# A change to a kernel

A Trainium2 kernel in raw Bass. Each change is traced through the code before it is run; then its result is given, and at the end why.

## The inputs

The reference program's inputs, by name, type and shape:

~~~text
x: float32 [8, 256, 256]
ctx_768: float32 [8, 256, 192]
mask_BxS2_if1: int32 [8, 256]
L0_xattn_Wq: float32 [256, 2048]
L0_xattn_Wk: float32 [192, 2048]
L0_xattn_Wv: float32 [192, 2048]
L0_xattn_Wo: float32 [2048, 256]
L0_xattn_gamma: float32 [256]
L0_xattn_beta: float32 [256]
~~~

## The kernel

This version passes the check below. Parts that the changes do not touch are left out, as marked.

~~~python
from contextlib import ExitStack
import numpy as np
import concourse.bass as bass
from concourse import mybir
F32 = mybir.dt.float32
F32R = mybir.dt.float32r
I32 = mybir.dt.int32
ALU = mybir.AluOpType
ACT = mybir.ActivationFunctionType
P = 128
B = 8
S = 256
KV = 256
H = 8
D = 256
DI = 256
DL = 192
EPS = 1e-5
SCALE = 1.0 / D ** 0.5
UP = DL - P
PAIRS = H // 2
STEPS = B * PAIRS
QT = S // P
KT = KV // P
IT = DI // P
DT = D // P
PW = 2 * P + 2 * UP
MASKED = -3.0e38
LAG = 2
SQ = 32
SQUARES = KV // SQ
ROWS = P // SQ
def attention_kernel(nc, xT, x, ctxT, ctx, mask, wqT, wkT, wvT, wo, gamma, beta, out, scratch):
    es = ExitStack()
    with es:
        def sb(name, shape, dt=F32):
            return es.enter_context(nc.sbuf_tensor(name, shape, dt))
        def bank(name, shape):
            return es.enter_context(nc.psum_tensor(name, shape, F32))
        def sem(name):
            return es.enter_context(nc.semaphore(name))
# ... lines 42 to 45 left out
        A_hi = sb("A_hi", [P, IT, PAIRS * PW], F32R)
        A_lo = sb("A_lo", [P, IT, PAIRS * PW], F32R)
        CL_hi = sb("CL_hi", [P, H, DI], F32R)
        CL_lo = sb("CL_lo", [P, H, DI], F32R)
        CU_hi = sb("CU_hi", [P, PAIRS, DI], F32R)
        CU_lo = sb("CU_lo", [P, PAIRS, DI], F32R)
        gamma_sb = sb("gamma_sb", [P, DI])
        beta_sb = sb("beta_sb", [P, DI])
        ident = sb("ident", [P, P])
        eps_col = sb("eps_col", [P, QT])
        power_col = sb("power_col", [P, QT])
        xT_raw = sb("xT_raw", [P, IT, S])
        xT_hi = sb("xT_hi", [P, IT, S], F32R)
        xT_lo = sb("xT_lo", [P, IT, S], F32R)
# ... lines 60 to 63 left out
        ctxL_hi = sb("ctxL_hi", [P, KT, P], F32R)
# ... lines 65 to 69 left out
        x_res = sb("x_res", [P, QT, DI])
        gL_hi = sb("gL_hi", [P, 2, S], F32R)
        gL_lo = sb("gL_lo", [P, 2, S], F32R)
        gU = sb("gU", [P, 2, S], F32R)
# ... lines 74 to 80 left out
        pT_hi = sb("pT_hi", [P, KT, 2, S], F32R)
        pT_lo = sb("pT_lo", [P, KT, 2, S], F32R)
        tL_hi = sb("tL_hi", [P, 2, S], F32R)
        tL_lo = sb("tL_lo", [P, 2, S], F32R)
        tU_small = sb("tU_small", [P, S])
        tU = sb("tU", [P, S])
        tU_hi = sb("tU_hi", [P, S], F32R)
        tU_lo = sb("tU_lo", [P, S], F32R)
        y = sb("y", [P, QT, DI])
        y_scaled = sb("y_scaled", [P, QT, DI])
        y_out = sb("y_out", [P, QT, DI])
        stats = sb("stats", [P, QT, 6])
        mean_var = sb("mean_var", [P, QT, 2])
        var_eps = sb("var_eps", [P, QT])
        rstd = sb("rstd", [P, QT])
        score_bank = [bank("score_bank0", [P, QT, KV]), bank("score_bank1", [P, QT, KV])]
        tL_bank = bank("tL_bank", [P, 2, S])
        tU_bank = bank("tU_bank", [P, 2, S])
        gL_bank = bank("gL_bank", [P, 2, S])
        gU_bank = bank("gU_bank", [P, 2, S])
        out_bank = bank("out_bank", [P, QT, DI])
        spare_bank = bank("spare_bank", [P, 2, S])
        fold_banks = [spare_bank, out_bank, tL_bank, tU_bank]
        pT_banks = {STEPS - 2: [gL_bank, gU_bank], STEPS - 1: score_bank}
        q_head_in = [sem(f"q_head_in{h}") for h in range(2)]
        q_weights_in = [sem(f"q_weights_in{j}") for j in range(PAIRS)]
        o_weights_in = [sem(f"o_weights_in{j}") for j in range(PAIRS)]
        affine_in = sem("affine_in")
        xT_in = sem("xT_in")
        ctxT_in = sem("ctxT_in")
        ctx_in = sem("ctx_in")
        mask_in = sem("mask_in")
        x_res_in = sem("x_res_in")
        out_stored = sem("out_stored")
# ... lines 115 to 141 left out
        pT_hi_done = sem("pT_hi_done")
        pT_split = sem("pT_split")
        t_product = sem("t_product")
        t_hi_done = sem("t_hi_done")
        tU_small_done = sem("tU_small_done")
        tU_summed = sem("tU_summed")
        t_split = sem("t_split")
        out_product = sem("out_product")
        out_bank_read = sem("out_bank_read")
        stats_done = sem("stats_done")
        mean_done = sem("mean_done")
        var_eps_done = sem("var_eps_done")
        rstd_done = sem("rstd_done")
        y_scaled_done = sem("y_scaled_done")
        y_out_done = sem("y_out_done")
        waits_passed = sem("waits_passed")
        block = es.enter_context(nc.Block())
        def batch_of(src, b):
            if isinstance(b, int):
                return src[b]
            return src[bass.ds(b, 1)].rearrange("o p a c -> p (o a) c")
        @block.sync
        def _(sp):
            def load_xT(b):
                sp.dma_start(xT_raw[:], batch_of(xT, b)).then_inc(xT_in, 16)
            def load_ctxT(b):
                sp.dma_start(ctxT_raw[:], batch_of(ctxT, b)).then_inc(ctxT_in, 16)
            def load_ctx(b):
                sp.dma_start(ctx_raw[:], batch_of(ctx, b)).then_inc(ctx_in, 16)
            def load_x_res(b):
                sp.dma_start(x_res[:], batch_of(x, b)).then_inc(x_res_in, 16)
            def load_mask(b):
                src = mask[b:b + 1] if isinstance(b, int) else mask[bass.ds(b, 1)]
                sp.dma_start(mask_raw[:], src.broadcast_to((P, KV))).then_inc(mask_in, 16)
            def store_out(b):
                sp.wait_ge(y_out_done, QT * b + QT)
                sp.dma_start(batch_of(out, b), y_out[:]).then_inc(out_stored, 16)
            sp.sem_inc(out_stored, 16)
            for j in range(PAIRS):
                if j > 0:
                    tiles = slice(2 * j * DT, 2 * (j + 1) * DT)
                    sp.dma_start(wk_raw[:, tiles], wkT[:, tiles]).then_inc(q_weights_in[j], 16)
                    sp.dma_start(wq_raw[:, tiles], wqT[:, tiles]).then_inc(q_weights_in[j], 16)
                else:
                    for h in range(2):
                        tiles = slice(h * DT, (h + 1) * DT)
                        sp.dma_start(wk_raw[:, tiles], wkT[:, tiles]).then_inc(q_head_in[h], 16)
                    load_xT(0)
            load_ctxT(0)
            load_mask(0)
            load_ctx(0)
            for j in range(PAIRS):
                tiles = slice(2 * j * DT, 2 * (j + 1) * DT)
                sp.dma_start(wv_raw[:, tiles], wvT[:, tiles]).then_inc(o_weights_in[j], 16)
                sp.dma_start(wo_raw[:, tiles], wo[:, tiles]).then_inc(o_weights_in[j], 16)
            load_x_res(0)
            sp.dma_start(gamma_sb[:], gamma.broadcast_to((P, DI))).then_inc(affine_in, 16)
            sp.dma_start(beta_sb[:], beta.broadcast_to((P, DI))).then_inc(affine_in, 16)
            def load_ahead(b):
                sp.wait_ge(xT_split, b)
                load_xT(b)
                sp.wait_ge(ctxT_split, b)
                load_ctxT(b)
                sp.wait_ge(mask_lowered, b)
                load_mask(b)
            def load_ctx_ahead(b):
                sp.wait_ge(ctx_split, 2 * b)
                load_ctx(b)
            def load_residual(b):
                sp.wait_ge(out_bank_read, b + 1)
                load_x_res(b)
            def carry_squares(t, j, raw_free=True):
                sp.wait_ge(squares_done, 2 * QT * t + 2 * QT)
                sp.dma_start(scratch[j].rearrange("i c k jj r -> (i c) (k jj r)"),
                             squares[:].rearrange("p s n r -> p (s n r)")).then_inc(squares_stored, 16)
                sp.wait_ge(squares_stored, 16 * t + 16)
                if raw_free:
                    sp.wait_ge(pT_split, 2 * (t - 2) + 2)
                for jj in range(ROWS):
                    sp.dma_start(pT_raw[j % 2][SQ * jj:SQ * (jj + 1)].rearrange("c k i n r -> c k i (n r)"),
                                 scratch[j][:, :, :, jj, :].rearrange("i c k r -> c k i r")).then_inc(pT_in[j % 2], 16)
# ... lines 223 to 234 left out
                store_out(b - 1)
                carry_squares(PAIRS * b + 3, 3)
                carry_squares(PAIRS * b + 4, 0)
            carry_squares(STEPS - 3, 1)
            load_residual(B - 1)
            store_out(B - 2)
            store_out(B - 1)
            sp.wait_ge(out_stored, 16 * B + 16)
        @block.tensor
        def _(pe):
            def split_products(into, pairs, first=True, last=True, shared=False):
                for n, (stationary, moving) in enumerate(pairs):
                    ins = nc.tensor.matmul(into, stationary, moving, start=first and n == 0,
                                           stop=last and n == len(pairs) - 1, skip_group_check=shared)
                return ins
            def fold_A(h):
                if h < 2:
                    pe.wait_ge(q_head_in[h], 32)
                elif h % 2 == 0:
                    pe.wait_ge(q_weights_in[h // 2], 32)
                if h >= len(fold_banks):
                    pe.wait_ge(A_split, 2 * (h - len(fold_banks)) + 2)
                dst = fold_banks[h % len(fold_banks)][:].rearrange("p a c -> p (a c)")
                for i in range(IT):
                    for d in range(DT):
                        ins = nc.tensor.matmul(dst[:, i * DL:(i + 1) * DL],
                                               wq_raw[:, h * DT + d, i * P:(i + 1) * P],
                                               wk_raw[:, h * DT + d, :], start=d == 0, stop=d == DT - 1)
                ins.then_inc(A_product, 1)
            def fold_C(j):
                pe.wait_ge(o_weights_in[j], 32)
                if j == 0:
                    pe.wait_ge(A_split, 2 * H)
                if j >= 2:
                    pe.wait_ge(C_split, 2 * (j - 2) + 2)
                lower, upper = fold_banks[2 * (j % 2)], fold_banks[2 * (j % 2) + 1]
                for hh in range(2):
                    h = 2 * j + hh
                    for d in range(DT):
                        ins = nc.tensor.matmul(lower[:, hh, :], wv_raw[:, h * DT + d, 0:P],
                                               wo_raw[:, h * DT + d, :], start=d == 0, stop=d == DT - 1)
                ins.then_inc(C_product, 1)
                for hh in range(2):
                    h = 2 * j + hh
                    for d in range(DT):
                        ins = nc.tensor.matmul(upper[hh * UP:(hh + 1) * UP, 0, :],
                                               wv_raw[:, h * DT + d, P:DL],
                                               wo_raw[:, h * DT + d, :], start=d == 0, stop=d == DT - 1)
                ins.then_inc(C_product, 1)
            def query_products(t, j, b):
                if j == 0:
                    pe.wait_ge(xT_split, b + 1)
                col = j * PW
                def tile(into, at):
                    pairs = []
                    for i in range(IT):
                        hi, lo = A_hi[:, i, at:at + P], A_lo[:, i, at:at + P]
                        pairs += [(hi, xT_hi[:, i, :]), (hi, xT_lo[:, i, :]), (lo, xT_hi[:, i, :])]
                    return split_products(into, pairs)
                tile(gU_bank[:, 0, :], col + 2 * P).then_inc(g_product, 1)
                tile(gL_bank[:, 0, :], col)
                tile(gL_bank[:, 1, :], col + P).then_inc(g_product, 1)
            def scores(t, j, b):
                if j == 0:
                    pe.wait_ge(ctxT_split, b + 1)
                for hh in range(2):
                    if hh == 0:
                        pe.wait_ge(g_hi_done, 3 * t + 3)
                        pe.wait_ge(g_split, 3 * t + 2)
                    for q in range(QT):
                        rows = slice(q * P, (q + 1) * P)
                        hi, lo, up = gL_hi[:, hh, rows], gL_lo[:, hh, rows], gU[:, hh, rows]
                        split_products(score_bank[hh][:, q, :],
                                       [(up, ctxT_hi[:, 1, :]), (up, ctxT_lo[:, 1, :]),
                                        (hi, ctxT_hi[:, 0, :]), (hi, ctxT_lo[:, 0, :])], last=False)
                        if hh == 0 and q == 0:
                            pe.wait_ge(g_split, 3 * t + 3)
                        ins = split_products(score_bank[hh][:, q, :], [(lo, ctxT_hi[:, 0, :])], first=False)
                    ins.then_inc(scores_done, 1)
            def transposes(t):
                for hh in range(2):
                    pe.wait_ge(probs_done, 2 * t + 1 + hh)
                    for k in range(KT):
                        for q in range(QT):
                            ins = nc.tensor.transpose(pT_banks[t][hh][:, k, q * P:(q + 1) * P],
                                                      probs[t % 2][:, hh * QT + q, k * P:(k + 1) * P],
                                                      ident[:])
                    ins.then_inc(pT_done, 1)
            def context_products(t, j, b):
                if j == 0:
                    pe.wait_ge(C_split, 2 * PAIRS)
                    pe.wait_ge(ctx_split, 2 * b + 2)
                pe.wait_ge(pT_hi_done, 2 * t + 2)
                split_products(tL_bank[:], [(part[:, k, :], pT_hi[:, k]) for k in range(KT)
                                            for part in (ctxL_hi, ctxL_lo)], last=False)
                hi_lo = [ctxU[:, :, 0:2 * UP], ctxU[:, :, UP:3 * UP]]
                for hh in range(2):
                    split_products(tU_bank[:, hh, :], [(hi_lo[hh][:, k], pT_hi[:, k, hh]) for k in range(KT)],
                                   first=hh == 0, last=False, shared=True)
                pe.wait_ge(pT_split, 2 * t + 2)
                split_products(tL_bank[:], [(ctxL_hi[:, k, :], pT_lo[:, k]) for k in range(KT)],
                               first=False).then_inc(t_product, 1)
                for hh in range(2):
                    ins = split_products(tU_bank[:, hh, :], [(hi_lo[hh][:, k], pT_lo[:, k, hh]) for k in range(KT)],
                                         first=False, shared=True)
                ins.then_inc(t_product, 1)
            def output_products(t, j, b):
                if j == 0:
                    pe.wait_ge(out_bank_read, b + 1)
                pe.wait_ge(t_split, 2 * t + 1)
                for q in range(QT):
                    rows = slice(q * P, (q + 1) * P)
                    pairs = []
                    for hh in range(2):
                        hi, lo, h = tL_hi[:, hh, rows], tL_lo[:, hh, rows], 2 * j + hh
                        pairs += [(hi, CL_hi[:, h]), (hi, CL_lo[:, h]), (lo, CL_hi[:, h])]
                    split_products(out_bank[:, q, :], pairs, first=j == 0 and q == 0, last=False, shared=True)
                pe.wait_ge(t_split, 2 * t + 2)
                for q in range(QT):
                    rows = slice(q * P, (q + 1) * P)
                    hi, lo = tU_hi[:, rows], tU_lo[:, rows]
                    pairs = [(hi, CU_hi[:, j]), (hi, CU_lo[:, j]), (lo, CU_hi[:, j])]
                    ins = split_products(out_bank[:, q, :], pairs, first=False, last=j == PAIRS - 1, shared=True)
                ins.then_inc(out_product, 1)
            def step(t, j, b, before=True, after=True):
                jb, bb = (j - LAG) % PAIRS, b - 1 if j < LAG else b
                ja, ba = (j + 1) % PAIRS, b + 1 if j == PAIRS - 1 else b
                scores(t, j, b)
                if before:
                    context_products(t - LAG, jb, bb)
                if after:
                    query_products(t + 1, ja, ba)
                if before:
                    output_products(t - LAG, jb, bb)
            for h in range(H - 2):
                fold_A(h)
            pe.wait_ge(A_split, 4)
            query_products(0, 0, 0)
            for h in range(H - 2, H):
                fold_A(h)
# ... lines 375 to 382 left out
            with pe.Fori(0, B - 1) as b:
                step(PAIRS * b + 2, 2, b)
                step(PAIRS * b + 3, 3, b)
                step(PAIRS * b + 4, 0, b + 1)
                step(PAIRS * b + 5, 1, b + 1)
            step(STEPS - 2, 2, B - 1)
            step(STEPS - 1, 3, B - 1, after=False)
            pe.wait_ge(constants, 3)
            transposes(STEPS - 2)
            transposes(STEPS - 1)
            context_products(STEPS - 2, 2, B - 1)
            output_products(STEPS - 2, 2, B - 1)
            context_products(STEPS - 1, 3, B - 1)
            output_products(STEPS - 1, 3, B - 1)
        @block.scalar
        def _(act):
            def hi_part(dst, src):
                return nc.scalar.activation(dst, src, ACT.Copy)
            def A_hi_part(h):
                act.wait_ge(A_product, h + 1)
                src = fold_banks[h % len(fold_banks)][:].rearrange("p a c -> p (a c)")[:, 0:IT * DL] \
                    .rearrange("p (i f) -> p i f", i=IT)
                low = (h // 2) * PW + (h % 2) * P
                up = (h // 2) * PW + 2 * P + (h % 2) * UP
                hi_part(A_hi[:, :, low:low + P], src[:, :, 0:P]).then_inc(A_hi_done, 1)
                hi_part(A_hi[:, :, up:up + UP], src[:, :, P:DL]).then_inc(A_hi_done, 1)
            def C_hi_part(j):
                lower, upper = fold_banks[2 * (j % 2)], fold_banks[2 * (j % 2) + 1]
                act.wait_ge(C_product, 2 * j + 1)
                hi_part(CL_hi[:, 2 * j:2 * j + 2, :], lower[:]).then_inc(C_hi_done, 1)
                act.wait_ge(C_product, 2 * j + 2)
                hi_part(CU_hi[:, j, :], upper[:, 0, :]).then_inc(C_hi_done, 1)
            def ctxT_hi_part(b):
                act.wait_ge(ctxT_in, 16 * b + 16)
                hi_part(ctxT_hi[:], ctxT_raw[:]).then_inc(ctxT_hi_done, 1)
            def gU_hi_part(t):
                act.wait_ge(g_product, 2 * t + 1)
                hi_part(gU[0:UP, 0, :], gU_bank[0:UP, 0, :]).then_inc(g_hi_done, 1)
                hi_part(gU[UP:P, 1, :], gU_bank[UP:P, 0, :]).then_inc(g_hi_done, 1)
            def gL_hi_part(t):
                act.wait_ge(g_product, 2 * t + 2)
                hi_part(gL_hi[:], gL_bank[:]).then_inc(g_hi_done, 1)
            def exponentials(t, j):
                if not (isinstance(t, int) and t < 2):
                    act.wait_ge(squares_done, 2 * QT * (t - 1))
                for n in range(2 * QT):
                    act.wait_ge(max_done, 4 * t + 1 + n)
                    nc.scalar.activation(probs[j % 2][:, n, :], neg_scores[:, n, :], ACT.Exp,
                                         bias=neg_max[:, n:n + 1], scale=-1.0,
                                         accum_out=row_sum[:, n:n + 1]).then_inc(exp_done, 1)
            def xT_hi_part(b):
                act.wait_ge(xT_in, 16 * b + 16)
                hi_part(xT_hi[:], xT_raw[:]).then_inc(xT_hi_done, 1)
            def pT_hi_part(t, j):
                if isinstance(t, int) and t in pT_banks:
                    for hh in range(2):
                        act.wait_ge(pT_done, 2 * (t - STEPS + 2) + 1 + hh)
                        hi_part(pT_hi[:, :, hh, :], pT_banks[t][hh][:]).then_inc(pT_hi_done, 1)
                    return
                act.wait_ge(pT_in[j % 2], 16 * ROWS // 2 * (t - j % 2) + 16 * ROWS)
                for k in range(KT):
                    hi_part(pT_hi[:, k].rearrange("p hh (q i r) -> p (hh q) i r", q=QT, i=ROWS),
                            pT_raw[j % 2][:, k].rearrange("p i n r -> p n i r")).then_inc(pT_hi_done, 1)
            def ctx_hi_part(b):
                act.wait_ge(ctx_in, 16 * b + 16)
                lower, upper = ctx_raw[:, :, 0:P], ctx_raw[:, :, P:DL]
                hi_part(ctxL_hi[:], lower).then_inc(ctx_hi_done, 1)
                hi_part(ctxU[:, :, 0:UP], upper).then_inc(ctx_hi_done, 1)
                hi_part(ctxU[:, :, 2 * UP:3 * UP], upper).then_inc(ctx_hi_done, 1)
            def t_hi_part(t):
                act.wait_ge(t_product, 2 * t + 1)
                hi_part(tL_hi[:], tL_bank[:]).then_inc(t_hi_done, 1)
                act.wait_ge(t_product, 2 * t + 2)
                nc.scalar.activation(tU_small[0:UP, :], tU_bank[UP:P, 0, :], ACT.Copy).then_inc(tU_small_done, 1)
                nc.scalar.activation(tU_small[UP:P, :], tU_bank[0:UP, 1, :], ACT.Copy).then_inc(tU_small_done, 1)
            def tU_hi_part(t):
                act.wait_ge(tU_summed, 2 * t + 2)
                hi_part(tU_hi[:], tU[:]).then_inc(t_hi_done, 1)
            def step(t, j, b, before=True, after=True):
                exponentials(t, j)
                if j == PAIRS - 1 and after:
                    ctxT_hi_part(b + 1)
                if before:
                    t_hi_part(t - LAG)
                if after:
                    gU_hi_part(t + 1)
                if before:
                    tU_hi_part(t - LAG)
                if after:
                    gL_hi_part(t + 1)
                if j == 2 and after and not (isinstance(b, int) and b == B - 1):
                    xT_hi_part(b + 1)
                if j == 1:
                    ctx_hi_part(b)
                pT_hi_part(t - 1, (j - 1) % PAIRS)
# ... lines 478 to 507 left out
            step(STEPS - 2, 2, B - 1)
            exponentials(STEPS - 1, 3)
            t_hi_part(STEPS - 3)
            tU_hi_part(STEPS - 3)
            for t in (STEPS - 2, STEPS - 1):
                pT_hi_part(t, t % PAIRS)
                t_hi_part(t)
                tU_hi_part(t)
        @block.vector
        def _(dve):
            def waited():
                dve.sem_inc(waits_passed, 1)
            def lo_part(dst, whole, hi):
                return nc.vector.tensor_tensor(dst, whole, hi.bitcast(F32), ALU.subtract)
            def A_lo_part(h):
                src = fold_banks[h % len(fold_banks)][:].rearrange("p a c -> p (a c)")[:, 0:IT * DL] \
                    .rearrange("p (i f) -> p i f", i=IT)
                low = (h // 2) * PW + (h % 2) * P
                up = (h // 2) * PW + 2 * P + (h % 2) * UP
                dve.wait_ge(A_hi_done, 2 * h + 2)
                lo_part(A_lo[:, :, low:low + P], src[:, :, 0:P], A_hi[:, :, low:low + P]).then_inc(A_split, 1)
                lo_part(A_lo[:, :, up:up + UP], src[:, :, P:DL], A_hi[:, :, up:up + UP]).then_inc(A_split, 1)
            def C_lo_part(j):
                lower, upper = fold_banks[2 * (j % 2)], fold_banks[2 * (j % 2) + 1]
                dve.wait_ge(C_hi_done, 2 * j + 1)
                lo_part(CL_lo[:, 2 * j:2 * j + 2, :], lower[:], CL_hi[:, 2 * j:2 * j + 2, :]).then_inc(C_split, 1)
                dve.wait_ge(C_hi_done, 2 * j + 2)
                lo_part(CU_lo[:, j, :], upper[:, 0, :], CU_hi[:, j, :]).then_inc(C_split, 1)
            def lower_mask(b):
                dve.wait_ge(mask_in, 16 * b + 16)
                nc.vector.tensor_scalar(mask_low[:], mask_raw[:], 0, MASKED, ALU.is_equal,
                                        ALU.mult).then_inc(mask_lowered, 1)
            def finish_mask(b):
                dve.wait_ge(mask_lowered, b + 1)
                nc.vector.tensor_scalar(mask_bias[:], mask_low[:], 4.0, None, ALU.mult).then_inc(mask_ready, 1)
            def gU_lo_part(t):
                dve.wait_ge(g_hi_done, 3 * t + 2)
                lo_part(gU[UP:P, 0, :], gU_bank[0:UP, 0, :], gU[0:UP, 0, :]).then_inc(g_split, 1)
                lo_part(gU[0:UP, 1, :], gU_bank[UP:P, 0, :], gU[UP:P, 1, :]).then_inc(g_split, 1)
            def gL_lo_part(t):
                dve.wait_ge(g_hi_done, 3 * t + 3)
                lo_part(gL_lo[:], gL_bank[:], gL_hi[:]).then_inc(g_split, 1)
            def maxima(t, b):
                for hh in range(2):
                    dve.wait_ge(mask_ready, b + 1)
                    dve.wait_ge(scores_done, 2 * t + 1 + hh)
                    waited()
                    for q in range(QT):
                        n = hh * QT + q
                        nc.vector.tensor_tensor_reduce(
                            out=neg_scores[:, n, :], in0=score_bank[hh][:, q, :], in1=mask_bias[:],
                            scale=-SCALE, scalar=3.0e38, op0=ALU.add, op1=ALU.min,
                            accum_out=neg_max[:, n:n + 1]).then_inc(max_done, 1)
            def inverse_sum(t, hh):
                if isinstance(t, int) and t == STEPS - 1:
                    dve.wait_ge(probs_done, 2 * t - 1 + hh)
                dve.wait_ge(exp_done, 4 * t + QT * (hh + 1))
                nc.vector.reciprocal(inv_sum[:, QT * hh:QT * hh + QT],
                                     row_sum[:, QT * hh:QT * hh + QT]).then_inc(inv_done, 1)
            def transpose_squares(t, j, hh):
                if hh == 0 and not (isinstance(t, int) and t == 0):
                    dve.wait_ge(squares_stored, 16 * t)
                dve.wait_ge(probs_done, 2 * t + 1 + hh)
                for n in range(QT * hh, QT * hh + QT):
                    nc.vector.transpose(squares[:, :, n, :],
                                        probs[j % 2][:, n, :].rearrange("p (s c) -> p s c", c=SQ)) \
                        .then_inc(squares_done, 1)
            def pT_lo_part(t):
                for hh in range(2):
                    dve.wait_ge(pT_hi_done, 2 * t + 1 + hh)
                    lo_part(pT_lo[:, :, hh, :], pT_banks[t][hh][:], pT_hi[:, :, hh, :]).then_inc(pT_split, 1)
            def t_lo_part_lower(t):
                dve.wait_ge(t_hi_done, 2 * t + 1)
                lo_part(tL_lo[:], tL_bank[:], tL_hi[:]).then_inc(t_split, 1)
            def tU_sum(t):
                dve.wait_ge(tU_small_done, 2 * t + 2)
                for hh, part in enumerate((slice(0, UP), slice(UP, P))):
                    nc.vector.tensor_tensor(tU[part, :], tU_bank[part, hh, :], tU_small[part, :],
                                            ALU.add).then_inc(tU_summed, 1)
            def t_lo_part_upper(t):
                dve.wait_ge(t_hi_done, 2 * t + 2)
                lo_part(tU_lo[:], tU[:], tU_hi[:]).then_inc(t_split, 1)
            def add_residual(b):
                dve.wait_ge(x_res_in, 16 * b + 16)
                dve.wait_ge(out_product, PAIRS * b + PAIRS)
                nc.vector.tensor_tensor(y[:], out_bank[:], x_res[:], ALU.add).then_inc(out_bank_read, 1)
            def statistics(b):
                dve.wait_ge(out_bank_read, b + 2)
                for q in range(QT):
                    nc.vector.bn_stats(stats[:, q, :], y[:, q, :]).then_inc(stats_done, 1)
                for q in range(QT):
                    dve.wait_ge(stats_done, QT * b + q + 1)
                    waited()
                    nc.vector.bn_aggr(mean_var[:, q, :], stats[:, q, :]).then_inc(mean_done, 1)
            def centre(b):
                for q in range(QT):
                    if q == 0:
                        dve.wait_ge(mean_done, QT * b + QT)
                    nc.vector.scalar_tensor_tensor(
                        y_scaled[:, q, :], y[:, q, :], mean_var[:, q, 0:1], gamma_sb[:],
                        ALU.subtract, ALU.mult).then_inc(y_scaled_done, 1)
            def normalise(b):
                dve.wait_ge(rstd_done, b + 1)
                dve.wait_ge(out_stored, 16 * b + 16)
                for q in range(QT):
                    dve.wait_ge(y_scaled_done, QT * b + q + 1)
                    nc.vector.scalar_tensor_tensor(
                        y_out[:, q, :], y_scaled[:, q, :], rstd[:, q:q + 1], beta_sb[:],
                        ALU.mult, ALU.add).then_inc(y_out_done, 1)
            def step(t, j, b, before=True, after=True, ends=None):
                by_squares = not (isinstance(t, int) and t in pT_banks)
                if ends is not None and j == 2:
                    add_residual(ends)
                maxima(t, b)
                if ends is not None and j == 2:
                    statistics(ends)
                inverse_sum(t, 0)
                if ends is not None and j == 3:
                    centre(ends)
                inverse_sum(t, 1)
                if ends is not None and j == 3:
                    normalise(ends)
                if j == 3 and after:
                    finish_mask(b + 1)
                if before:
                    t_lo_part_lower(t - LAG)
                    tU_sum(t - LAG)
                if after:
                    gU_lo_part(t + 1)
                if before:
                    t_lo_part_upper(t - LAG)
                if by_squares:
                    transpose_squares(t, j, 0)
                if after:
                    gL_lo_part(t + 1)
                if by_squares:
                    transpose_squares(t, j, 1)
                if j == 2 and not (isinstance(b, int) and b == B - 1):
                    lower_mask(b + 1)
# ... lines 647 to 672 left out
            C_lo_part(3)
            dve.wait_ge(affine_in, 32)
            for t in range(2, PAIRS + 2):
                step(t, t % PAIRS, t // PAIRS)
# ... lines 677 to 679 left out
                step(PAIRS * b + 4, 0, b + 1)
                step(PAIRS * b + 5, 1, b + 1)
            step(STEPS - 2, 2, B - 1, ends=B - 2)
            step(STEPS - 1, 3, B - 1, after=False, ends=B - 2)
            for t in (STEPS - 2, STEPS - 1):
                pT_lo_part(t)
                t_lo_part_lower(t)
                tU_sum(t)
                t_lo_part_upper(t)
            add_residual(B - 1)
            statistics(B - 1)
            centre(B - 1)
            normalise(B - 1)
        @block.gpsimd
        def _(pool):
            nc.gpsimd.memset(ident[:], 0.0).then_inc(constants, 1)
            nc.gpsimd.memset(eps_col[:], EPS)
            nc.gpsimd.memset(power_col[:], -0.5).then_inc(constants, 1)
            pool.wait_ge(constants, 2)
            nc.gpsimd.affine_select(out=ident[:], in_=ident[:], compare_op=ALU.not_equal, fill=1.0, base=0,
                                    pattern=[[-1, P]], channel_multiplier=1).then_inc(constants, 1)
            def normalise_probs(t, j):
                for hh in range(2):
                    rows = slice(QT * hh, QT * hh + QT)
                    inv = inv_sum[:, rows].rearrange("p (n o) -> p n o", o=1).broadcast_to((P, QT, KV))
                    pool.wait_ge(inv_done, 2 * t + 1 + hh)
                    nc.gpsimd.tensor_tensor(probs[j % 2][:, rows, :], probs[j % 2][:, rows, :], inv, ALU.mult) \
                        .then_inc(probs_done, 1)
            def deviation(b):
                pool.wait_ge(mean_done, QT * b + QT)
                nc.gpsimd.tensor_tensor(var_eps[:], mean_var[:, :, 1], eps_col[:], ALU.add).then_inc(var_eps_done, 1)
                pool.wait_ge(var_eps_done, b + 1)
                nc.gpsimd.tensor_tensor(rstd[:], var_eps[:], power_col[:], ALU.pow).then_inc(rstd_done, 1)
            def lo_part(dst, whole, hi):
                return nc.gpsimd.tensor_tensor(dst, whole, hi.bitcast(F32), ALU.subtract)
            def xT_lo_part(b):
                pool.wait_ge(xT_hi_done, b + 1)
                lo_part(xT_lo[:], xT_raw[:], xT_hi[:]).then_inc(xT_split, 1)
            def pT_lo_part(t, j):
                for k in range(KT):
                    pool.wait_ge(pT_hi_done, 2 * t + 1 + k)
                    nc.gpsimd.tensor_tensor(
                        pT_lo[:, k].rearrange("p hh (q i r) -> p (hh q) i r", q=QT, i=ROWS),
                        pT_raw[j % 2][:, k].rearrange("p i n r -> p n i r"),
                        pT_hi[:, k].rearrange("p hh (q i r) -> p (hh q) i r", q=QT, i=ROWS).bitcast(F32),
                        ALU.subtract).then_inc(pT_split, 1)
            def ctxT_lo_part(b):
                pool.wait_ge(ctxT_hi_done, b + 1)
                lo_part(ctxT_lo[:], ctxT_raw[:], ctxT_hi[:]).then_inc(ctxT_split, 1)
            def ctx_lo_part(b):
                pool.wait_ge(ctx_hi_done, 3 * b + 3)
                lower, upper = ctx_raw[:, :, 0:P], ctx_raw[:, :, P:DL]
                lo_part(ctxL_lo[:], lower, ctxL_hi[:]).then_inc(ctx_split, 1)
                lo_part(ctxU[:, :, UP:2 * UP], upper, ctxU[:, :, 0:UP]).then_inc(ctx_split, 1)
            def step(t, j, b, ends=None):
                normalise_probs(t, j)
                if j == PAIRS - 1 and not (isinstance(b, int) and b == B - 1):
                    ctxT_lo_part(b + 1)
                if j == 1:
                    ctx_lo_part(b)
                if ends is not None:
                    deviation(ends)
                if j == 2 and not (isinstance(b, int) and b == B - 1):
                    xT_lo_part(b + 1)
                pT_lo_part(t - 1, (j - 1) % PAIRS)
# ... lines 745 to 750 left out
                step(PAIRS * b + 2, 2, b, ends=b - 1)
                step(PAIRS * b + 3, 3, b)
                step(PAIRS * b + 4, 0, b + 1)
                step(PAIRS * b + 5, 1, b + 1)
            step(STEPS - 2, 2, B - 1, ends=B - 2)
            normalise_probs(STEPS - 1, 3)
            deviation(B - 1)
def kernel(x, ctx_768, mask_BxS2_if1, L0_xattn_Wq, L0_xattn_Wk, L0_xattn_Wv, L0_xattn_Wo, L0_xattn_gamma,
           L0_xattn_beta):
    import concourse.bacc as bacc
    from concourse.bass_utils import run_bass_kernel_spmd
    def tiles(a):
        *lead, rows, cols = a.shape
        return np.ascontiguousarray(np.moveaxis(a.reshape(*lead, rows // P, P, cols), -3, -2))
    x, ctx, mask = np.asarray(x), np.asarray(ctx_768), np.asarray(mask_BxS2_if1)
    wq, wk, wv, wo = (np.asarray(w) for w in (L0_xattn_Wq, L0_xattn_Wk, L0_xattn_Wv, L0_xattn_Wo))
    ctxT = ctx.transpose(0, 2, 1)
    arrays = {
        "xT": tiles(x.transpose(0, 2, 1)),
        "x": tiles(x),
        "ctxT": tiles(np.concatenate([ctxT, ctxT[:, P:]], axis=1)),
        "ctx": tiles(ctx),
        "mask": np.ascontiguousarray(mask),
        "wqT": tiles(wq.T),
        "wkT": tiles(wk.T),
        "wvT": tiles(wv.T),
        "wo": tiles(wo),
        "gamma": np.asarray(L0_xattn_gamma).reshape(1, DI),
        "beta": np.asarray(L0_xattn_beta).reshape(1, DI),
    }
    nc = bacc.Bacc("TRN2", target_bir_lowering=False, num_devices=1)
    inputs = {f"in_{name}": a for name, a in arrays.items()}
    args = [nc.dram_tensor(name, a.shape, mybir.dt.from_np(a.dtype), kind="ExternalInput").ap()
            for name, a in inputs.items()]
    out = nc.dram_tensor("out", (B, P, QT, DI), F32, kind="ExternalOutput").ap()
    scratch = nc.dram_tensor("scratch", (PAIRS, ROWS, SQ, KT, ROWS, 2 * QT * SQ), F32, kind="Internal").ap()
    attention_kernel(nc, *args, out, scratch)
    result = run_bass_kernel_spmd(nc, [inputs], core_ids=[0])
    rows = result.results[0]["out"]
    return np.ascontiguousarray(rows.transpose(0, 2, 1, 3)).reshape(B, S, DI)
~~~

## The check

Each version is built for the chip and then run in the instruction-level simulator with its race detector on. The run must end, and the outputs must be finite and agree with the reference within bounds. A version can fail by a data race, a semaphore race, a deadlock, NaN or inf, wrong values, a read of memory that it has not written, or a refusal by the build. The simulator fills memory that was never written with NaN and refuses most reads of bytes that still belong to an earlier tile. The race detector takes semaphore waits and drains, with what follows from them, as order. Queue order serves between TensorE's matmuls and transposes, except in the row-tile case below; on another engine it does not order a compute instruction's write after an earlier compute instruction's read, whatever the distance. It also counts as data races, when nothing orders them, two engines on one PSUM bank and 32-partition quadrant, reads included; two matmuls from different row tiles of one tiling mode into one bank and quadrant; and two Pool instructions in which different Q7 cores both read or both write the same 16 partitions, the cores being counted from each operand's start partition. A wait on an engine's compute instruction covers its earlier compute instructions. Most reads of SBUF or PSUM bytes last written under another tensor's name are refused, padding included.

## Change 1, to the kernel above

~~~diff
--- before.py
+++ after.py
@@ -102,6 +102,15 @@
         spare_bank = bank("spare_bank", [P, 2, S])
         fold_banks = [spare_bank, out_bank, tL_bank, tU_bank]
         pT_banks = {STEPS - 2: [gL_bank, gU_bank], STEPS - 1: score_bank}
+        def places(name, t):
+            if not (isinstance(t, int) and t == STEPS - 1):
+                return {"pT": (pT_hi[:], pT_lo[:]),
+                        "tL": (tL_bank, tL_hi[:], tL_lo[:]),
+                        "tU": (tU_bank, tU_hi[:], tU_lo[:])}[name]
+            wide = [A[:, 0, 0:KT * 2 * S].rearrange("p (k hh s) -> p k hh s", k=KT, hh=2) for A in (A_hi, A_lo)]
+            return {"pT": (wide[0], wide[1]),
+                    "tL": (spare_bank, xT_hi[:], xT_lo[:]),
+                    "tU": (gL_bank, gU[:, 0, :], gU[:, 1, :])}[name]
         q_head_in = [sem(f"q_head_in{h}") for h in range(2)]
         q_weights_in = [sem(f"q_weights_in{j}") for j in range(PAIRS)]
         o_weights_in = [sem(f"o_weights_in{j}") for j in range(PAIRS)]
@@ -238,8 +247,10 @@
             carry_squares(STEPS - 3, 1)
             load_residual(B - 1)
             store_out(B - 2)
-            store_out(B - 1)
-            sp.wait_ge(out_stored, 16 * B + 16)
+            for q in range(QT):
+                sp.wait_ge(y_out_done, QT * (B - 1) + 1 + q)
+                sp.dma_start(out[B - 1][:, q, :], y_out[:, q, :]).then_inc(out_stored, 16)
+            sp.wait_ge(out_stored, 16 * (B + QT))
         @block.tensor
         def _(pe):
             def split_products(into, pairs, first=True, last=True, shared=False):
@@ -324,48 +335,56 @@
                 if j == 0:
                     pe.wait_ge(C_split, 2 * PAIRS)
                     pe.wait_ge(ctx_split, 2 * b + 2)
+                (hi, lo), tL, tU = places("pT", t), places("tL", t)[0], places("tU", t)[0]
                 pe.wait_ge(pT_hi_done, 2 * t + 2)
-                split_products(tL_bank[:], [(part[:, k, :], pT_hi[:, k]) for k in range(KT)
+                split_products(tL[:], [(part[:, k, :], hi[:, k]) for k in range(KT)
                                             for part in (ctxL_hi, ctxL_lo)], last=False)
                 hi_lo = [ctxU[:, :, 0:2 * UP], ctxU[:, :, UP:3 * UP]]
                 for hh in range(2):
-                    split_products(tU_bank[:, hh, :], [(hi_lo[hh][:, k], pT_hi[:, k, hh]) for k in range(KT)],
+                    split_products(tU[:, hh, :], [(hi_lo[hh][:, k], hi[:, k, hh]) for k in range(KT)],
                                    first=hh == 0, last=False, shared=True)
                 pe.wait_ge(pT_split, 2 * t + 2)
-                split_products(tL_bank[:], [(ctxL_hi[:, k, :], pT_lo[:, k]) for k in range(KT)],
+                split_products(tL[:], [(ctxL_hi[:, k, :], lo[:, k]) for k in range(KT)],
                                first=False).then_inc(t_product, 1)
                 for hh in range(2):
-                    ins = split_products(tU_bank[:, hh, :], [(hi_lo[hh][:, k], pT_lo[:, k, hh]) for k in range(KT)],
+                    ins = split_products(tU[:, hh, :], [(hi_lo[hh][:, k], lo[:, k, hh]) for k in range(KT)],
                                          first=False, shared=True)
                 ins.then_inc(t_product, 1)
             def output_products(t, j, b):
+                (_, L_hi, L_lo), (_, U_hi, U_lo) = places("tL", t), places("tU", t)
+                def lower(q):
+                    rows = slice(q * P, (q + 1) * P)
+                    pairs = []
+                    for hh in range(2):
+                        hi, lo, h = L_hi[:, hh, rows], L_lo[:, hh, rows], 2 * j + hh
+                        pairs += [(hi, CL_hi[:, h]), (hi, CL_lo[:, h]), (lo, CL_hi[:, h])]
+                    split_products(out_bank[:, q, :], pairs, first=j == 0 and q == 0, last=False, shared=True)
+                def upper(q):
+                    rows = slice(q * P, (q + 1) * P)
+                    hi, lo = U_hi[:, rows], U_lo[:, rows]
+                    pairs = [(hi, CU_hi[:, j]), (hi, CU_lo[:, j]), (lo, CU_hi[:, j])]
+                    return split_products(out_bank[:, q, :], pairs, first=False, last=j == PAIRS - 1, shared=True)
                 if j == 0:
                     pe.wait_ge(out_bank_read, b + 1)
                 pe.wait_ge(t_split, 2 * t + 1)
-                for q in range(QT):
-                    rows = slice(q * P, (q + 1) * P)
-                    pairs = []
-                    for hh in range(2):
-                        hi, lo, h = tL_hi[:, hh, rows], tL_lo[:, hh, rows], 2 * j + hh
-                        pairs += [(hi, CL_hi[:, h]), (hi, CL_lo[:, h]), (lo, CL_hi[:, h])]
-                    split_products(out_bank[:, q, :], pairs, first=j == 0 and q == 0, last=False, shared=True)
+                lower(0)
+                if isinstance(t, int) and t == STEPS - 1:
+                    pe.wait_ge(t_split, 2 * t + 2)
+                    upper(0).then_inc(out_product, 1)
+                    lower(1)
+                    upper(1).then_inc(out_product, 1)
+                    return
+                lower(1)
                 pe.wait_ge(t_split, 2 * t + 2)
-                for q in range(QT):
-                    rows = slice(q * P, (q + 1) * P)
-                    hi, lo = tU_hi[:, rows], tU_lo[:, rows]
-                    pairs = [(hi, CU_hi[:, j]), (hi, CU_lo[:, j]), (lo, CU_hi[:, j])]
-                    ins = split_products(out_bank[:, q, :], pairs, first=False, last=j == PAIRS - 1, shared=True)
-                ins.then_inc(out_product, 1)
-            def step(t, j, b, before=True, after=True):
+                upper(0)
+                upper(1).then_inc(out_product, 1)
+            def step(t, j, b):
                 jb, bb = (j - LAG) % PAIRS, b - 1 if j < LAG else b
                 ja, ba = (j + 1) % PAIRS, b + 1 if j == PAIRS - 1 else b
                 scores(t, j, b)
-                if before:
-                    context_products(t - LAG, jb, bb)
-                if after:
-                    query_products(t + 1, ja, ba)
-                if before:
-                    output_products(t - LAG, jb, bb)
+                context_products(t - LAG, jb, bb)
+                query_products(t + 1, ja, ba)
+                output_products(t - LAG, jb, bb)
             for h in range(H - 2):
                 fold_A(h)
             pe.wait_ge(A_split, 4)
@@ -386,13 +405,15 @@
                 step(PAIRS * b + 4, 0, b + 1)
                 step(PAIRS * b + 5, 1, b + 1)
             step(STEPS - 2, 2, B - 1)
-            step(STEPS - 1, 3, B - 1, after=False)
+            scores(STEPS - 1, 3, B - 1)
+            context_products(STEPS - 3, 1, B - 1)
             pe.wait_ge(constants, 3)
             transposes(STEPS - 2)
+            output_products(STEPS - 3, 1, B - 1)
             transposes(STEPS - 1)
             context_products(STEPS - 2, 2, B - 1)
+            context_products(STEPS - 1, 3, B - 1)
             output_products(STEPS - 2, 2, B - 1)
-            context_products(STEPS - 1, 3, B - 1)
             output_products(STEPS - 1, 3, B - 1)
         @block.scalar
         def _(act):
@@ -437,7 +458,7 @@
                 if isinstance(t, int) and t in pT_banks:
                     for hh in range(2):
                         act.wait_ge(pT_done, 2 * (t - STEPS + 2) + 1 + hh)
-                        hi_part(pT_hi[:, :, hh, :], pT_banks[t][hh][:]).then_inc(pT_hi_done, 1)
+                        hi_part(places("pT", t)[0][:, :, hh, :], pT_banks[t][hh][:]).then_inc(pT_hi_done, 1)
                     return
                 act.wait_ge(pT_in[j % 2], 16 * ROWS // 2 * (t - j % 2) + 16 * ROWS)
                 for k in range(KT):
@@ -451,13 +472,15 @@
                 hi_part(ctxU[:, :, 2 * UP:3 * UP], upper).then_inc(ctx_hi_done, 1)
             def t_hi_part(t):
                 act.wait_ge(t_product, 2 * t + 1)
-                hi_part(tL_hi[:], tL_bank[:]).then_inc(t_hi_done, 1)
+                L_bank, L_hi, _ = places("tL", t)
+                hi_part(L_hi, L_bank[:]).then_inc(t_hi_done, 1)
                 act.wait_ge(t_product, 2 * t + 2)
-                nc.scalar.activation(tU_small[0:UP, :], tU_bank[UP:P, 0, :], ACT.Copy).then_inc(tU_small_done, 1)
-                nc.scalar.activation(tU_small[UP:P, :], tU_bank[0:UP, 1, :], ACT.Copy).then_inc(tU_small_done, 1)
+                U_bank = places("tU", t)[0]
+                nc.scalar.activation(tU_small[0:UP, :], U_bank[UP:P, 0, :], ACT.Copy).then_inc(tU_small_done, 1)
+                nc.scalar.activation(tU_small[UP:P, :], U_bank[0:UP, 1, :], ACT.Copy).then_inc(tU_small_done, 1)
             def tU_hi_part(t):
                 act.wait_ge(tU_summed, 2 * t + 2)
-                hi_part(tU_hi[:], tU[:]).then_inc(t_hi_done, 1)
+                hi_part(places("tU", t)[1], tU[:]).then_inc(t_hi_done, 1)
             def step(t, j, b, before=True, after=True):
                 exponentials(t, j)
                 if j == PAIRS - 1 and after:
@@ -511,6 +534,7 @@
             tU_hi_part(STEPS - 3)
             for t in (STEPS - 2, STEPS - 1):
                 pT_hi_part(t, t % PAIRS)
+            for t in (STEPS - 2, STEPS - 1):
                 t_hi_part(t)
                 tU_hi_part(t)
         @block.vector
@@ -575,18 +599,23 @@
             def pT_lo_part(t):
                 for hh in range(2):
                     dve.wait_ge(pT_hi_done, 2 * t + 1 + hh)
-                    lo_part(pT_lo[:, :, hh, :], pT_banks[t][hh][:], pT_hi[:, :, hh, :]).then_inc(pT_split, 1)
+                    hi, lo = places("pT", t)
+                    lo_part(lo[:, :, hh, :], pT_banks[t][hh][:], hi[:, :, hh, :]).then_inc(pT_split, 1)
             def t_lo_part_lower(t):
                 dve.wait_ge(t_hi_done, 2 * t + 1)
-                lo_part(tL_lo[:], tL_bank[:], tL_hi[:]).then_inc(t_split, 1)
+                L_bank, L_hi, L_lo = places("tL", t)
+                lo_part(L_lo, L_bank[:], L_hi).then_inc(t_split, 1)
             def tU_sum(t):
+                if isinstance(t, int) and t == STEPS - 1:
+                    dve.wait_ge(t_split, 2 * t)
                 dve.wait_ge(tU_small_done, 2 * t + 2)
                 for hh, part in enumerate((slice(0, UP), slice(UP, P))):
-                    nc.vector.tensor_tensor(tU[part, :], tU_bank[part, hh, :], tU_small[part, :],
+                    nc.vector.tensor_tensor(tU[part, :], places("tU", t)[0][part, hh, :], tU_small[part, :],
                                             ALU.add).then_inc(tU_summed, 1)
             def t_lo_part_upper(t):
                 dve.wait_ge(t_hi_done, 2 * t + 2)
-                lo_part(tU_lo[:], tU[:], tU_hi[:]).then_inc(t_split, 1)
+                _, U_hi, U_lo = places("tU", t)
+                lo_part(U_lo, tU[:], U_hi).then_inc(t_split, 1)
             def add_residual(b):
                 dve.wait_ge(x_res_in, 16 * b + 16)
                 dve.wait_ge(out_product, PAIRS * b + PAIRS)
@@ -599,21 +628,25 @@
                     dve.wait_ge(stats_done, QT * b + q + 1)
                     waited()
                     nc.vector.bn_aggr(mean_var[:, q, :], stats[:, q, :]).then_inc(mean_done, 1)
+            def centre_tile(q):
+                nc.vector.scalar_tensor_tensor(
+                    y_scaled[:, q, :], y[:, q, :], mean_var[:, q, 0:1], gamma_sb[:],
+                    ALU.subtract, ALU.mult).then_inc(y_scaled_done, 1)
+            def normalise_tile(b, q):
+                dve.wait_ge(y_scaled_done, QT * b + q + 1)
+                nc.vector.scalar_tensor_tensor(
+                    y_out[:, q, :], y_scaled[:, q, :], rstd[:, q:q + 1], beta_sb[:],
+                    ALU.mult, ALU.add).then_inc(y_out_done, 1)
             def centre(b):
                 for q in range(QT):
                     if q == 0:
                         dve.wait_ge(mean_done, QT * b + QT)
-                    nc.vector.scalar_tensor_tensor(
-                        y_scaled[:, q, :], y[:, q, :], mean_var[:, q, 0:1], gamma_sb[:],
-                        ALU.subtract, ALU.mult).then_inc(y_scaled_done, 1)
+                    centre_tile(q)
             def normalise(b):
                 dve.wait_ge(rstd_done, b + 1)
                 dve.wait_ge(out_stored, 16 * b + 16)
                 for q in range(QT):
-                    dve.wait_ge(y_scaled_done, QT * b + q + 1)
-                    nc.vector.scalar_tensor_tensor(
-                        y_out[:, q, :], y_scaled[:, q, :], rstd[:, q:q + 1], beta_sb[:],
-                        ALU.mult, ALU.add).then_inc(y_out_done, 1)
+                    normalise_tile(b, q)
             def step(t, j, b, before=True, after=True, ends=None):
                 by_squares = not (isinstance(t, int) and t in pT_banks)
                 if ends is not None and j == 2:
@@ -683,13 +716,26 @@
             step(STEPS - 1, 3, B - 1, after=False, ends=B - 2)
             for t in (STEPS - 2, STEPS - 1):
                 pT_lo_part(t)
+            for t in (STEPS - 2, STEPS - 1):
                 t_lo_part_lower(t)
                 tU_sum(t)
                 t_lo_part_upper(t)
-            add_residual(B - 1)
-            statistics(B - 1)
-            centre(B - 1)
-            normalise(B - 1)
+            for q in range(QT):
+                dve.wait_ge(out_product, STEPS + q)
+                if q == 0:
+                    dve.wait_ge(x_res_in, 16 * B)
+                nc.vector.tensor_tensor(y[:, q, :], out_bank[:, q, :], x_res[:, q, :], ALU.add) \
+                    .then_inc(out_bank_read, 1)
+                dve.wait_ge(out_bank_read, B + 1 + q)
+                nc.vector.bn_stats(stats[:, q, :], y[:, q, :]).then_inc(stats_done, 1)
+                dve.wait_ge(stats_done, QT * (B - 1) + 1 + q)
+                nc.vector.bn_aggr(mean_var[:, q, :], stats[:, q, :]).then_inc(mean_done, 1)
+                dve.wait_ge(mean_done, QT * (B - 1) + 1 + q)
+                centre_tile(q)
+            dve.wait_ge(out_stored, 16 * B)
+            for q in range(QT):
+                dve.wait_ge(rstd_done, B + q)
+                normalise_tile(B - 1, q)
         @block.gpsimd
         def _(pool):
             nc.gpsimd.memset(ident[:], 0.0).then_inc(constants, 1)
@@ -754,7 +800,14 @@
                 step(PAIRS * b + 5, 1, b + 1)
             step(STEPS - 2, 2, B - 1, ends=B - 2)
             normalise_probs(STEPS - 1, 3)
-            deviation(B - 1)
+            for q in range(QT):
+                col = slice(q, q + 1)
+                pool.wait_ge(mean_done, QT * (B - 1) + 1 + q)
+                nc.gpsimd.tensor_tensor(var_eps[:, col], mean_var[:, q, 1:2], eps_col[:, col], ALU.add) \
+                    .then_inc(var_eps_done, 1)
+                pool.wait_ge(var_eps_done, B + q)
+                nc.gpsimd.tensor_tensor(rstd[:, col], var_eps[:, col], power_col[:, col], ALU.pow) \
+                    .then_inc(rstd_done, 1)
 def kernel(x, ctx_768, mask_BxS2_if1, L0_xattn_Wq, L0_xattn_Wk, L0_xattn_Wv, L0_xattn_Wo, L0_xattn_gamma,
            L0_xattn_beta):
     import concourse.bacc as bacc
~~~

### Trace

1. Hunks in order.
 - `places(name, t)`: for t = STEPS-1 = 31, pT moves to slices of `A_hi`/`A_lo`; tL to `spare_bank`, `xT_hi`, `xT_lo`; tU to `gL_bank`, `gU[:, 0, :]`, `gU[:, 1, :]`.
 - sync: the last batch is stored in two DMAs; `out_stored` is awaited at `16 * (B + QT)`.
 - `context_products`: operands and banks through `places`.
 - `output_products`: `lower(q)`/`upper(q)`; at t = 31 the order is lower 0, upper 0, lower 1, upper 1, with two `out_product` increments.
 - PE tail: scores 31, context 29, transposes 30, output 29, transposes 31, context 30, context 31, output 30, output 31.
 - ACT: `places` in the hi parts; both pT_hi parts come before the t parts.
 - DVE: the same regrouping, a new wait `t_split, 2 * t` in `tU_sum`, and a per-q tail over `out_bank`, `y`, `stats`, `mean_var`.
 - Pool: per-q `var_eps` and `rstd` columns.

2. `places`, shapes. `A_hi` is [P, 2, 4*384 = 1536]; the slice takes KT*2*S = 1024 columns of index 0, so it fits and matches `pT_hi` [P, 2, 2, 256]. `xT_hi` is [P, 2, 256], like `tL_hi`. `gU[:, 0, :]` is [P, 256], like `tU_hi`. All are F32R as before, and the banks are [P, 2, 256] F32. Shapes hold.

3. Does the reuse of `A_hi` overtake a reader? The last query product is t = 31, reading columns 1152 to 1535; columns 0 to 1023 were read by earlier PE work. ACT writes at t = 31 only after `pT_done` reaches 3, raised by transposes(31), later on PE. DVE writes `A_lo` after `pT_hi_done` 63. Ordered by `act.wait_ge(pT_done, 2 * (t - STEPS + 2) + 1 + hh)`.

4. `xT_hi`, `xT_lo` and `gU` are last read by PE in query_products(31) and scores(31). ACT writes `xT_hi` after `t_product` 63, from context(31), which PE issues later. Pool's read of `xT_hi` for batch 7 was awaited by PE through `xT_split` 8. `gU[:, 0, :]` is written after `tU_summed` 64, which follows `t_product` 64. Each byte read at t = 31 is written by that step first, under its own name.

5. Banks at t = 31. `spare_bank` shows no other printed use after the folds, and `C_split, 2 * PAIRS` was awaited. `gL_bank` holds the t = 30 transposes of hh = 0; could context(31) overwrite them before DVE subtracts? context(30) comes before it on PE and waits `pT_split` 62, which covers DVE's reads, and `pT_hi_done` 62 covers ACT's. Closed.

6. Could DVE's increments of `pT_split` meet a wait meant for Pool's? Pool brings it to 60 at t = 29. context(29) waits `pT_split` 60 before transposes(30), and DVE's first increment depends on `pT_done` through ACT. The writers are therefore in order.

7. PE tail, circular waits. transposes(31) needs `probs_done` 64: Pool normalises once DVE's `inverse_sum(31, ...)` ends, which in the DVE step precedes the t = 29 parts. output(29) needs `t_split` 60, made by DVE in step 31 after ACT's t = 29 parts, which follow `exponentials(31)`. ACT then does pT 30, pT 31, t 30, t 31, and DVE the same. PE offers both context products before output(30). No cycle appears.

8. context(31) now precedes output(30), so `t_product` 64 no longer implies `t_split` 62. What holds DVE's write of `tU` behind its own read in `t_lo_part_upper(30)`? The new `dve.wait_ge(t_split, 2 * t)` asks for 62, which that read raises. ACT's rewrite of `tU_small` follows its `tU_summed` 62 wait. Both hazards are covered.

9. `tL_hi` at t = 30: ACT writes after `t_product` 61, from context(30), which follows output(29) on PE. The accumulators `tL_bank` and `tU_bank` at t = 30 are written after output(29) waited `t_split` 60. Safe.

10. Counts in the tail. `out_product` is 31 after output(30), then 32 after `upper(0)` and 33 after `upper(1)`; DVE waits `STEPS + q` = 32 and 33. For `out_bank_read`, statistics(b)'s wait of b + 2 after add_residual implies one initial increment; seven add_residuals give 8, and the two new ones 9 and 10, as in `B + 1 + q`. `mean_done` 15 and 16, `rstd_done` 8 and 9, and `out_stored` 16 + 7*16 + 2*16 = 160 = 16*10 all agree.

11. Who touches `out_bank` between `out_product` 32 and 33? PE runs
 `upper(0).then_inc(out_product, 1)`, `lower(1)`, `upper(1).then_inc(out_product, 1)`
with no wait between them: `t_split` 64 was already passed before `upper(0)`. DVE runs `dve.wait_ge(out_product, STEPS + q)`, for q = 0 at 32, and then reads `out_bank[:, q, :]` on all 128 partitions. Is the q = 1 half in another bank? `out_bank` is [P, 2, 256] F32, so 2*256*4 = 2048 bytes, exactly one 2 KiB bank. `lower(1)` issues six matmuls and `upper(1)` three, writing columns 256 to 511 on all four quadrants of that bank.

12. Could a semaphore separate the two after all? PE's only wait on `out_bank_read` is `if j == 0`, and here j = 3. DVE's q = 0 read waits for 32, not 33; its other wait, `x_res_in`, concerns a load gated on an earlier `out_bank_read`. Nothing puts `lower(1)` after the read or the read after `upper(1)`. The Trainium skill's PSUM page states that a TensorE write and a VectorE read in the same bank and quadrant at once raise a collision even at disjoint columns, and that readers mostly get wrong data. The check counts this pair as a data race.

13. The remaining places. For q = 1 DVE waits 33, after PE's last write. The DVE chain waits on its own semaphores between add, bn_stats, bn_aggr and centre. Pool's column operations start at partition 0 and wait `var_eps_done` between them. The `y_out` writes wait `out_stored` 128, met by the initial 16 and seven stores. The split store waits `y_out_done` 15 and 16. No second fault there.

14. Weighing. The aliases, reordered products and counts close, the nearest call being `tU`, closed by the added `t_split` wait. The unclosed place is the final batch's per-half handover: DVE reading half 0 of `out_bank` against PE writing half 1 in the same bank and all quadrants. The missing order does not depend on timing, so the detector should report it on every schedule. No earlier fault was found, and the forecast is a data race as a PSUM bank conflict.

Verdict before the run: it fails with a data race (chance of passing: 4 in 100).

### Result

The version failed with a data race.

~~~text
PsumBankConflict: PSUM bank conflict (core 0): DVE READ(out_bank) and the earlier PE WRITE(out_bank) both use PSUM bank 6, partitions 0-31, and nothing orders them: the earlier instruction is PE instruction #2320 and engine DVE is only synchronized with PE instructions through #2311.
Prior Instruction I-1084 :  PE Matmult out=[dt.float32@out_bank_set+256:[[512, 128], [1, 256]]] in=[dt.float32r@CU_hi_set+768:[[1024, 128], [1, 256]], dt.float32r@gU_set+384:[[512, 128], [1, 128]]] start_tensor_calc=False stop_tensor_calc=True tile_size=(128, 128) tile_position=(0, 0)  update:S[out_product]++1
Current Instruction I-2089 : DVE TensorTensor wait:S[x_res_in]>=128 out=[dt.float32@y_set:[[512, 128], [1, 256]]] in=[dt.float32@out_bank_set:[[512, 128], [1, 256]], dt.float32@x_res_set:[[512, 128], [1, 256]]] op=AluOpType.add  update:S[out_bank_read]++1
~~~

## Trying a fix

Steps 11 and 12 found this fault. PE #2320 is `upper(1)`'s last matmul, at `out_bank_set+256`; #2311, nine matmuls earlier, ends `upper(0)`. I-2089 is DVE's q = 0 add. A repair must place `lower(1)` after that add's `out_bank_read` increment.

~~~diff
--- before.py
+++ after.py
@@ -372,4 +372,5 @@
                     pe.wait_ge(t_split, 2 * t + 2)
                     upper(0).then_inc(out_product, 1)
+                    pe.wait_ge(out_bank_read, B + 1)
                     lower(1)
                     upper(1).then_inc(out_product, 1)
~~~

`out_bank_read` is 8 before the tail and 9 after the q = 0 add, so PE's new wait puts all nine q = 1 matmuls behind that read. The add needs only `out_product` 32 and `x_res_in` 128, whose load needs `out_bank_read` 8, so no cycle arises. A wrong count would deadlock, but the printed counts agree. The per-half stores and statistics remain. A hidden later fault is the remaining risk, though steps 10 and 13 close the tail. Chance of passing: 93 in 100.

The patched version passed the check.

The pass confirms the order and the tail's counts under the check; the patched version was not run on a chip. The patch cures the fault and gives up the overlap of the q = 1 matmuls with the q = 0 add. The sentence that a repair must place `lower(1)` after the add is too strict: moved before `upper(0)`, `lower(1)` is ordered before the read by `out_product` 32, and only the three matmuls of `upper(1)` have to wait for the add. The count of 8 assumes a left-out initial increment. "A wrong count would deadlock" holds for a low count; a high one would let PE pass early.

## Why change 1 failed

The rule is in the check and on the Trainium skill's PSUM page: accesses go by bank and quadrant, not by column. Before the change, one `out_product` increment at the end of `output_products` covered both halves, and `add_residual` waited for it.

A chip can be harmed too: the page records an error status and mostly wrong data for such a read when the two overlap, which is likely here, as PE goes straight on; the overlap itself is not run.

The trace in hindsight. Steps 11 and 12 decided it, and they hold: the missing wait, the shared bank, and the DVE read released before PE's last writes. Step 10 infers "one initial increment" of `out_bank_read` from the waits, because that line is left out; step 5 speaks only of printed uses of `spare_bank`. The failing run stops at this conflict, so it does not by itself prove the other closures. The patched version passes with the same banks and aliases, the same added wait in `tU_sum` and the same DVE and Pool tails, which supports steps 5, 8, 10 and 13 under the check. The new PE wait for `B + 1` leans on the count of step 10 as well. No second fault showed.

To carry over. When a wait on a whole PSUM result is split so that one half is read while the other is still accumulated, check whether both halves lie in the same bank and quadrant, since disjoint columns do not separate two engines.
